# A change to a kernel

A Trainium2 kernel in raw Bass. Each change is traced through the code before it is run; then its result is given, and at the end why.

## The inputs

From the reference program:

~~~python
kernel_name = 'mk_seq_postln_d1_jaxref_r8_9f6494'
_drawn_inputs = setup_inputs
def setup_inputs(seed: int=0):
    np.random.seed(seed)
    _w = jnp.asarray
    def _L0_attn_setup():
        import jax, jax.numpy as jnp
        import numpy as np
        import math
        DIM = 128
        NUM_HEADS = 16
        HEAD_DIM = DIM // NUM_HEADS
        BATCH = 4
        SEQ = 512
        def _feature_map(x, R):
            x = x / math.sqrt(HEAD_DIM)
            proj = jnp.einsum('bhnd,dm->bhnm', x, R)
            sq_norm = jnp.sum(x * x, axis=-1, keepdims=True)
            return jnp.exp(proj - 0.5 * sq_norm)
        key = jax.random.key(seed)
        ks = jax.random.split(key, 10)
        s = 1.0 / math.sqrt(DIM)
        return {'x': jax.random.normal(ks[0], (BATCH, SEQ, DIM), dtype=jnp.float32), 'Wq': jax.random.normal(ks[1], (DIM, DIM), dtype=jnp.float32) * s, 'bq': jax.random.normal(ks[2], (DIM,), dtype=jnp.float32) * 0.01, 'Wk': jax.random.normal(ks[3], (DIM, DIM), dtype=jnp.float32) * s, 'bk': jax.random.normal(ks[4], (DIM,), dtype=jnp.float32) * 0.01, 'Wv': jax.random.normal(ks[5], (DIM, DIM), dtype=jnp.float32) * s, 'bv': jax.random.normal(ks[6], (DIM,), dtype=jnp.float32) * 0.01, 'Wo': jax.random.normal(ks[7], (DIM, DIM), dtype=jnp.float32) * s, 'bo': jax.random.normal(ks[8], (DIM,), dtype=jnp.float32) * 0.01, 'R': jax.random.normal(ks[9], (HEAD_DIM, HEAD_DIM), dtype=jnp.float32) * 0.4}
    _L0_attn_in = _L0_attn_setup()
    def _L0_ffn_setup():
        import jax, jax.numpy as jnp
        import numpy as np
        E, H, I, K = (8, 128, 256, 2)
        B, S = (4, 256)
        key = jax.random.key(seed)
        k1, k2, k3, k4 = jax.random.split(key, 4)
        x = jax.random.normal(k1, (B, S, H), dtype=jnp.float32)
        router_w = jax.random.uniform(k2, (E, H), dtype=jnp.float32, minval=-1.0, maxval=1.0) / np.sqrt(H).astype(np.float32)
        w13 = jax.random.normal(k3, (E, H, 2 * I), dtype=jnp.float32) * 0.02
        w2 = jax.random.normal(k4, (E, I, H), dtype=jnp.float32) * 0.02
        return {'x': x, 'router_w': router_w, 'w13': w13, 'w2': w2}
    _L0_ffn_in = _L0_ffn_setup()
    _d = {'L0_attn_x': _L0_attn_in['x'], 'L0_attn_Wq': _L0_attn_in['Wq'], 'L0_attn_bq': _L0_attn_in['bq'], 'L0_attn_Wk': _L0_attn_in['Wk'], 'L0_attn_bk': _L0_attn_in['bk'], 'L0_attn_Wv': _L0_attn_in['Wv'], 'L0_attn_bv': _L0_attn_in['bv'], 'L0_attn_Wo': _L0_attn_in['Wo'], 'L0_attn_bo': _L0_attn_in['bo'], 'L0_attn_R': _L0_attn_in['R'], 'L0_ffn_router_w': _L0_ffn_in['router_w'], 'L0_ffn_w13': _L0_ffn_in['w13'], 'L0_ffn_w2': _L0_ffn_in['w2']}
    _x0 = _d['L0_attn_x']
    _d['L0_attn_x'] = jax.random.normal(jax.random.fold_in(jax.random.key(seed), 1), (32, 256, 128), dtype=_x0.dtype)
    del _x0
    return _d
def setup_inputs(seed=0):
    import zlib
    import numpy as np
    out = dict(_drawn_inputs(seed))
    spreads = {}
    factors = {'L0_attn_bq': 8.0,
     'L0_attn_bk': 8.0,
     'L0_attn_bo': 8.0,
     'L0_ffn_router_w': 8.0,
     'L0_ffn_w13': 8.0,
     'L0_ffn_w2': 8.0}
    for name, (base, spread) in spreads.items():
        noise = np.random.default_rng([zlib.crc32(name.encode()), seed]).standard_normal(out[name].shape)
        drawn = base * np.exp(spread * noise) if base else spread * noise
        out[name] = jnp.asarray(drawn.astype(out[name].dtype))
    for name, factor in factors.items():
        out[name] = (out[name] * factor).astype(out[name].dtype)
    return out
~~~

## The kernel

This version passes the check below. Parts that the changes do not touch are left out, as marked.

~~~python
from contextlib import ExitStack
import numpy as np
import concourse.bass as bass
from concourse import mybir
ALU = mybir.AluOpType
ACT = mybir.ActivationFunctionType
F32 = mybir.dt.float32
F32R = mybir.dt.float32r
BF16 = mybir.dt.bfloat16
U32 = mybir.dt.uint32
I32 = mybir.dt.int32
AX_X = mybir.AxisListType.X
P = 128
DIM = 128
HEADS = 16
HEAD_DIM = DIM // HEADS
BATCHES, SEQ = 32, 256
TOKENS = BATCHES * SEQ
EXPERTS = 8
INNER = 256
TOP_K = 2
LN_EPS = 1e-5
GT = 4
GROUPS = TOKENS // (GT * P)
TILES = TOKENS // P
HALVES = 2
HALF_GROUPS = GROUPS // HALVES
CONSTANTS = 10
PAYLOAD = 4
ROW = DIM + PAYLOAD
CHOICES = TOP_K * TOKENS
HALF_CHOICES = CHOICES // HALVES
UNROLL = 12
BLOCKS = -(-(HALF_CHOICES // P + EXPERTS - 1) // UNROLL) * UNROLL
REGION = TOKENS // HALVES + P
HALF_ROWS = EXPERTS * REGION + UNROLL * P
FILLS = HALVES * (EXPERTS + UNROLL)
TURNS = HALVES * BLOCKS // UNROLL
LEAD = 4
HALF_PAIRS = HALF_GROUPS // 2
QUADS = HALF_GROUPS // 4
FIRST_PAIRS = TURNS // 2 + 1
def moe_kernel(nc, x, weights_fold, weights_rest, w13, w2, out):
    with ExitStack() as ctx:
        def sb(name, shape, dt=F32):
            return ctx.enter_context(nc.sbuf_tensor(name, shape, dt))
        def bank(name, shape, dt=F32):
            return ctx.enter_context(nc.psum_tensor(name, shape, dt))
        def sem(name):
            return ctx.enter_context(nc.semaphore(name))
        sorted_rows = nc.dram_tensor("sorted_rows", [HALVES * HALF_ROWS, ROW], F32, kind="Internal").ap()
        expert_out = nc.dram_tensor("expert_out", [CHOICES + FILLS * P, DIM], F32, kind="Internal").ap()
# ... lines 53 to 69 left out
        before = sb("before", [P, P], BF16)
# ... lines 71 to 86 left out
        x_all = sb("x_all", [P, TILES, DIM])
# ... lines 88 to 143 left out
        pair_in = sb("pair_in", [P, 4, 2, TOP_K, 2 * DIM])
        stats2 = sb("stats2", [P, 4, GT, 6])
        meanvar2 = sb("meanvar2", [P, 4, GT, 2])
        var_eps2 = sb("var_eps2", [P, 4, GT])
        rstd2 = sb("rstd2", [P, 4, GT])
        shift2 = sb("shift2", [P, 4, GT])
        B = [bank(f"bank{n}", [P, 512]) for n in range(8)]
# ... lines 151 to 158 left out
        pair_loaded = [sem(f"pair_loaded{b}") for b in range(4)]
        out_stored = sem("out_stored")
# ... lines 161 to 174 left out
        f_add, f_stat, f_mv, f_eps, f_rstd, f_shift, f_fin = (sem(n) for n in ("f_add", "f_stat", "f_mv", "f_eps", "f_rstd", "f_shift", "f_fin"))
        x_tok = x.rearrange("(n h) (p t) d -> n p h t d", n=GROUPS, h=2, t=2)
        def x_group(n):
            return x_all[:, n * GT:(n + 1) * GT, :].rearrange("p (h t) d -> p h t d", h=2)
        def live(g):
            return not isinstance(g, int) or 0 <= g < GROUPS
        def first(g):
            return isinstance(g, int) and g == 0
        def bc(ap, axis, shape):
            return ap.unsqueeze(axis).to_broadcast(shape)
        def constants_stand(eng):
            eng.wait_ge(c_dve, CONSTANTS)
        def known(eng, value):
            return value if isinstance(value, int) else eng.compute_val(value)
        def stage_a_turns(eng, turn):
            def straight(lo, hi, h):
                for i in range(lo, hi):
                    turn(i, h, i % 2)
            def pairs(lo, hi, h):
                with eng.Fori(lo, hi, 2) as i:
                    turn(i, h, lo % 2)
                    turn(i + 1, h, (lo + 1) % 2)
# ... lines 197 to 203 left out
        def _(sp):
# ... lines 205 to 218 left out
            def load_groups(lo, hi):
                with sp.Fori(lo, hi) as n:
                    group = x_tok[bass.ds(n, 1)].rearrange("n p h t d -> (n p) h t d")
                    constants_stand(sp)
                    sp.wait_ge(pe_xT, n)
                    sp.dma_start(x_in_v, group).then_inc(xg_in, 16)
            def fill(h):
                sp.wait_ge(fill_ready, h + 1)
                for s in scattered:
                    sp.wait_ge(s, (h + 1) * (16 * HALF_CHOICES // P // 2))
                starts = nc.values_load_multi_w_load_instructions(
                    fill_at[0:1, h, :], (mybir.EngineType.SP,), min_val=0, max_val=HALVES * HALF_ROWS - P,
                    skip_runtime_bounds_check_because="a region has a block's rows to spare")[1]
                for e in range(EXPERTS):
                    sp.dma_start(sorted_rows[bass.ds(starts[e], P), :], fill_rows[:, h * EXPERTS + e, :]
                                 ).then_inc(filled[h], 16)
            load_groups(3, 5)
            sp.wait_ge(fill_rows_ready, 1)
            for h in range(HALVES):
                lo = h * HALF_ROWS + EXPERTS * REGION
                dst = sorted_rows[lo:lo + UNROLL * P, :].rearrange("(u p) r -> p u r", p=P)
                sp.dma_start(dst, fill_rows[:, HALVES * EXPERTS + h * UNROLL:HALVES * EXPERTS + (h + 1) * UNROLL, :]
                             ).then_inc(dummy_out, 16)
            load_groups(5, GROUPS)
            fill(0)
            def load_turn(i):
                rows = nc.values_load_multi_w_load_instructions(
                    blk_row[0:1, bass.ds(i * UNROLL, UNROLL)], (mybir.EngineType.SP,),
                    min_val=0, max_val=HALVES * HALF_ROWS - P,
                    skip_runtime_bounds_check_because="a block lies in its expert's region or among the stand-ins")[1]
                for u in range(UNROLL):
                    if not (isinstance(i, int) and i == 0):
                        weighted = known(sp, (i - 1) * UNROLL + u + 1)
                        constants_stand(sp)
                        sp.wait_ge(d_yw, weighted)
                    sp.dma_start(blk_in[:, u, :], sorted_rows[bass.ds(rows[u], P), :]).then_inc(blk_loaded[u], 16)
            sp.wait_ge(dummy_out, 16 * HALVES)
            sp.wait_ge(table_ready, 1)
            sp.wait_ge(filled[0], 16 * EXPERTS)
            load_turn(0)
            with sp.Fori(1, 3) as i:
                load_turn(i)
            fill(1)
            with sp.Fori(3, TURNS // 2) as i:
                load_turn(i)
            sp.wait_ge(table_ready, 2)
            sp.wait_ge(filled[1], 16 * EXPERTS)
            load_turn(TURNS // 2)
            pair = expert_out[0:CHOICES, :].rearrange("(n h p t) d -> n p h (t d)", n=GROUPS, h=2, p=P)
            def load_pair(b, g, again):
                if again is not None:
                    read = known(sp, again)
                    constants_stand(sp)
                    sp.wait_ge(f_add, read)
                src = pair[g] if isinstance(g, int) else \
                    pair[bass.ds(g, 1)].rearrange("n p h e -> (n p) h e")
                sp.dma_start(pair_in[:, b, :, :, :].rearrange("p h a b -> p h (a b)"), src
                             ).then_inc(pair_loaded[b], 16)
            load_turn(FIRST_PAIRS)
            for u in range(UNROLL):
                sp.wait_ge(blk_stored[u], 16 * (TURNS // 2))
            load_pair(0, 0, None)
            load_pair(1, 1, None)
            with sp.Fori(1, HALF_PAIRS) as m:
                load_turn(FIRST_PAIRS + m)
                load_pair(0, 2 * m, 2 * m - 1)
                load_pair(1, 2 * m + 1, 2 * m)
            load_turn(TURNS - 1)
            for u in range(UNROLL):
                sp.wait_ge(blk_stored[u], 16 * TURNS)
            sp.wait_ge(f_add, HALF_GROUPS)
            with sp.Fori(QUADS, 2 * QUADS) as q:
                for b in range(4):
                    load_pair(b, 4 * q + b, 4 * q + b - 3)
            sp.wait_ge(out_stored, 16 * GROUPS)
        @block.gpsimd
        def _(pool):
            nc.gpsimd.memset(ident[:, :], 0.0).then_inc(c_pool, 1)
            nc.gpsimd.memset(before[:, :], 1.0).then_inc(c_pool, 1)
# ... lines 298 to 324 left out
            def turn(i, h, par):
                c, d = i - 2, i - 3
                def scatter(t, k):
                    pool.indirect_dma_start(
                        out=sorted_rows[:, :],
                        out_offset=bass.IndirectOffsetOnAxis(
                            ap=slots[:, 1 - par, t, k:k + 1], axis=0),
                        in_=rows_now[:, 1 - par, t, :],
                        in_offset=None).then_inc(scattered[1 - par], 16)
                if live(c):
                    pool.wait_ge(dv_eps, c + 1)
# ... lines 336 to 342 left out
                        scatter(t, 0)
                        scatter(t, 1)
            pool.wait_ge(c_dve, CONSTANTS)
            stage_a_turns(pool, turn)
            def inverse_std(b, g, again):
                if again is not None:
                    pool.wait_ge(f_fin, again)
                pool.wait_ge(f_eps, g + 1)
                nc.gpsimd.tensor_tensor(rstd2[:, b, :], var_eps2[:, b, :], minus_half[:, :],
                                        ALU.pow).then_inc(f_rstd, 1)
            def store_turn(i, m=None):
                for u in range(UNROLL):
                    if m is not None and u in (4, 8):
                        b = u // 4 - 1
                        inverse_std(b, 2 * m + b, None if isinstance(m, int) and m == 0 else 2 * m + b - 1)
                    read = known(pool, i * 2 + (1 if u < UNROLL // 2 else 2))
                    weighted = known(pool, i * UNROLL + u + 1)
                    constants_stand(pool)
                    pool.wait_ge(d_pay, read)
                    pool.wait_ge(d_yw, weighted)
                    pool.indirect_dma_start(
                        out=expert_out[:, :],
                        out_offset=bass.IndirectOffsetOnAxis(ap=blk_dst[:, u:u + 1], axis=0),
                        in_=blk_out[:, u, :], in_offset=None).then_inc(blk_stored[u], 16)
            with pool.Fori(0, FIRST_PAIRS) as i:
                store_turn(i)
# ... lines 369 to 371 left out
            store_turn(TURNS - 1)
            pool.wait_ge(f_fin, HALF_GROUPS)
            with pool.Fori(QUADS, 2 * QUADS) as q:
                for b in range(4):
                    inverse_std(b, 4 * q + b, 4 * q + b - 3)
        @block.scalar
        def _(act):
            act.wait_ge(c_pe, 2)
            nc.scalar.activation(wqrT[:, :], B[0][:, 0:P], ACT.Copy).then_inc(c_act, 1)
            nc.scalar.activation(wkrT[:, :], B[1][:, 0:P], ACT.Copy).then_inc(c_act, 1)
            nc.scalar.activation(bqr[:, :], B[0][:, P:P + 1], ACT.Copy).then_inc(c_act, 1)
            nc.scalar.activation(bkr[:, :], B[1][:, P:P + 1], ACT.Copy).then_inc(c_act, 1)
            act.wait_ge(rest_in, 16)
            nc.scalar.activation(router_s[:, :], router_in, ACT.Copy, scale=2.0).then_inc(c_act, 1)
            act.wait_ge(c_act, 5)
            def round_weights(experts):
                for e in experts:
                    nc.scalar.activation(w13_hi[:, e, :], w13_s[:, e, :], ACT.Copy, scale=2.0).then_inc(w13_h, 1)
            def turn(i, h, par):
                n, a, b, c = i + 1, i, i - 1, i - 2
                if live(a):
                    act.wait_ge(pe_q, a + 1)
                    nc.scalar.activation(q_sq[:, :], B[1][:, :], ACT.Square, bias=bq_s[:, :]).then_inc(ac_q2, 1)
                if live(b):
                    act.wait_ge(pe_kT, b + 1)
                    nc.scalar.activation(k_tok[:, :, :], B[3][:, :].rearrange("p (t d) -> p t d", t=GT),
                                         ACT.Copy).then_inc(ac_kT, 1)
                if live(a):
                    act.wait_ge(pe_k, a + 1)
                    nc.scalar.activation(k_sq[:, :], B[2][:, :], ACT.Square, bias=bk_s[:, :]).then_inc(ac_k2, 1)
                if live(c):
                    act.wait_ge(dv_shift, c + 1)
                    if not (isinstance(c, int) and c < 2):
                        act.wait_ge(scattered[par], (c - par) * (8 * TOP_K * GT))
                    for t in range(GT):
                        st = nc.scalar.activation(rows_now[:, par, t, 0:DIM], resid[:, t, :], ACT.Identity,
                                                  bias=shift[:, t:t + 1], scale=rstd[:, t:t + 1])
                    st.then_inc(ac_rows, 1)
                if live(a):
                    act.wait_ge(pe_fq, a + 1)
                    if not first(a):
                        act.wait_ge(pe_att, a)
                    nc.scalar.activation(q_feat[:, :], B[1][:, :], ACT.Exp, bias=bqr[:, :]).then_inc(ac_fq, 1)
                if live(c):
                    act.wait_ge(pe_x2T, c + 1)
                    nc.scalar.activation(x2T[:, :, :], B[6][:, :].rearrange("p (t d) -> p t d", t=GT),
                                         ACT.Copy).then_inc(ac_x2T, 1)
                if live(a):
                    act.wait_ge(pe_fk, a + 1)
                    nc.scalar.activation(k_feat[:, :], B[2][:, :], ACT.Exp, bias=bkr[:, :]).then_inc(ac_fk, 1)
                if live(b):
                    act.wait_ge(pe_attT, b + 1)
                    nc.scalar.activation(attnT[:, :, :], B[4][:, :].rearrange("p (t d) -> p t d", t=GT),
                                         ACT.Copy).then_inc(ac_attT, 1)
                if live(n):
                    act.wait_ge(pe_xT, n + 1)
                    nc.scalar.activation(xT[:, :], B[0][:, :], ACT.Copy).then_inc(ac_xT, 1)
                if live(c):
                    act.wait_ge(dv_gap, c + 1)
                    nc.scalar.activation(exp8[:, :, :], gap8[:, :, :], ACT.Exp).then_inc(ac_exp8, 1)
                if isinstance(i, int) and 0 <= i < 4:
                    act.wait_ge(w13_in, 16)
                    round_weights(range(i * EXPERTS // 4, (i + 1) * EXPERTS // 4))
            stage_a_turns(act, turn)
            def silu(j, u):
                act.wait_ge(d_h, j + 1)
                nc.scalar.activation(silu_g[:, u % 2, :], B[u % 2][:, 0:INNER], ACT.Silu).then_inc(d_silu, 1)
            def hidden_out(j, u):
                act.wait_ge(d_hT, j + 1)
                nc.scalar.activation(hiddenT[:, u % 2, :], B[2 + u % 2][:, 0:INNER], ACT.Copy).then_inc(d_hTc, 1)
            def round_x(j, u):
                act.wait_ge(d_xT, j + 1)
                nc.scalar.activation(blk_xT_hi[:, u % 2, :], B[4 + u % 2][:, 0:P], ACT.Copy).then_inc(d_xTh, 1)
            out_v = out.rearrange("(n h) (p t) d -> n p h t d", n=GROUPS, h=2, t=2)
            def finish(b, g):
                shifted = known(act, g + 1)
                constants_stand(act)
                act.wait_ge(f_shift, shifted)
                mine = x_all[:, bass.ds(g * GT, GT), :]
                for t in range(GT):
                    st = nc.scalar.activation(mine[:, t, :], mine[:, t, :], ACT.Identity,
                                              bias=shift2[:, b, t:t + 1], scale=rstd2[:, b, t:t + 1])
                st.then_inc(f_fin, 1)
                act.wait_ge(f_fin, g + 1)
                dst = out_v[g] if isinstance(g, int) else out_v[bass.ds(g, 1)].rearrange("n p h t d -> (n p) h t d")
                act.dma_start(dst, mine.rearrange("p (h t) d -> p h t d", h=2)).then_inc(out_stored, 16)
            def expert_turn(i, start, end, m=None):
                if start:
                    round_x(0, 0)
                    round_x(1, 1)
                for u in range(UNROLL):
                    j = i * UNROLL + u
                    silu(j, u)
                    if not (end and u >= UNROLL - 2):
                        round_x(j + 2, u)
                    if not (start and u == 0):
                        hidden_out(j - 1, (u - 1) % 2)
                    if m is not None and u in (UNROLL - 3, UNROLL - 1):
                        which = (u - UNROLL + 3) // 2
                        finish(which, 2 * m + which)
            expert_turn(0, True, False)
            with act.Fori(1, FIRST_PAIRS) as i:
                expert_turn(i, False, False)
            expert_turn(FIRST_PAIRS, False, False, 0)
            with act.Fori(1, HALF_PAIRS) as m:
                expert_turn(m + FIRST_PAIRS, False, False, m)
            expert_turn(TURNS - 1, False, True)
            hidden_out(TURNS * UNROLL - 1, 1)
            with act.Fori(QUADS, 2 * QUADS) as q:
                for b in range(4):
                    finish(b, 4 * q + b)
        @block.vector
        def _(dve):
            dve.wait_ge(c_pool, 8)
            hm = head_mask[:, :, :].rearrange("p h d -> p (h d)")
            nc.vector.tensor_scalar(neg_half_sum[:, :], hm, -0.5 / HEAD_DIM, None, ALU.mult).then_inc(c_dve, 1)
            nc.vector.tensor_copy(iota_e[:, :], iota_ei[:, :]).then_inc(c_dve, 1)
            nc.vector.tensor_copy(tok2_f[:, :], tok2_i[:, :]).then_inc(c_dve, 1)
            nc.vector.tensor_copy(region_f[:, :, :], region_i[:, :, :]).then_inc(c_dve, 1)
            nc.vector.tensor_copy(blk_f[:, :], blk_i[:, :]).then_inc(c_dve, 1)
            nc.vector.tensor_copy(blk_row_f[:, :, :], blk_row_i[:, :, :]).then_inc(c_dve, 1)
            nc.vector.tensor_copy(place[:, 0, GT, :], region_i[:, 0, :]).then_inc(c_dve, 1)
            nc.vector.tensor_copy(place[:, HALF_GROUPS + 1, GT, :], region_i[:, 1, :]).then_inc(c_dve, 1)
            nc.vector.tensor_copy(kv_den[:, 0, DIM:DIM + HEADS], head_mask[:, :, 0]).then_inc(c_dve, 1)
            nc.vector.tensor_copy(kv_den[:, 1, DIM:DIM + HEADS], head_mask[:, :, 0]).then_inc(c_dve, 1)
# ... lines 497 to 514 left out
            def turn(i, h, par):
                a, b, c, d = i, i - 1, i - 2, i - 3
                if live(c):
# ... lines 518 to 520 left out
                    else:
                        dve.wait_ge(x_in_b, 16 * (GROUPS - 3))
                    nc.vector.tensor_tensor(resid[:, :, :], B[5][:, :].rearrange("p (t d) -> p t d", t=GT),
                                            x_all[:, bass.ds(c * GT, GT), :], ALU.add).then_inc(dv_res, 1)
                    dve.wait_ge(dv_res, c + 1)
                    for t in range(GT):
                        st = nc.vector.bn_stats(stats[:, t, :], resid[:, t, :])
                    st.then_inc(dv_stat, 1)
                    constants_stand(dve)
                    dve.wait_ge(dv_stat, c + 1)
                    for t in range(GT):
                        st = nc.vector.bn_aggr(meanvar[:, t, :], stats[:, t, :])
                    st.then_inc(dv_mv, 1)
                    dve.wait_ge(dv_mv, c + 1)
                    nc.vector.tensor_scalar(var_eps[:, :], meanvar[:, :, 1], 4.0, 4.0 * LN_EPS,
                                            ALU.mult, ALU.add).then_inc(dv_eps, 1)
                if live(d):
                    dve.wait_ge(pe_place, d + 1)
                    nc.vector.tensor_tensor(
                        place[:, bass.ds(d + h + 1, 1), :, :].rearrange("p a t e -> p (a t) e"),
                        B[7][:, 64:64 + (GT + 1) * EXPERTS].rearrange("p (t e) -> p t e", e=EXPERTS),
                        place[:, bass.ds(d + h, 1), GT, :].to_broadcast([P, GT + 1, EXPERTS]),
                        ALU.add).then_inc(dv_place, 1)
                    dve.wait_ge(dv_place, d + 1)
                    nc.vector.tensor_tensor(
# ... lines 546 to 549 left out
                    with nc.allow_low_precision(reason="row numbers are whole and below 2**24"):
                        nc.vector.tensor_reduce(
                            slots[:, 1 - par, :, :].rearrange("p t k -> p k t"),
                            picked[:, :, :, :], AX_X, ALU.add).then_inc(dv_slot, 1)
                if live(c):
                    dve.wait_ge(pl_rstd, c + 1)
# ... lines 556 to 582 left out
                if live(c):
# ... lines 584 to 608 left out
                    dve.wait_ge(dv_wd, c + 1)
                    nc.vector.tensor_tensor(wden2[:, :], wden[:, :], exp8[:, :, 1], ALU.add).then_inc(dv_wd2, 1)
                    pay = rows_now[:, par, :, :]
                    nc.vector.tensor_copy(pay[:, :, DIM:DIM + 1], tok2_f[:, bass.ds(c * GT, GT)].unsqueeze(2))
# ... lines 613 to 616 left out
                    nc.vector.scalar_tensor_tensor(pay[:, :, DIM + 3:DIM + 4], exp8[:, :, 1:2], -1.0,
                                                   pay[:, :, DIM + 2:DIM + 3], ALU.add, ALU.mult).then_inc(dv_pay, 1)
                if isinstance(i, int) and i == GROUPS:
                    table_counts(0)
# ... lines 621 to 627 left out
            def table_counts(h):
# ... lines 629 to 632 left out
                dve.wait_ge(tb, n + 1)
                nc.vector.tensor_scalar(count_i[:, :], count_f[:, :], float(P - 1), None, ALU.add).then_inc(tb, 1)
                dve.wait_ge(tb, n + 2)
                nc.vector.tensor_scalar(nblk_i[:, :], count_i[:, :], P.bit_length() - 1, None,
# ... lines 637 to 640 left out
                nc.vector.tensor_tensor_scan(end_f[:, :], ones8[:, :], nblk_f[:, :], 0.0,
                                             ALU.mult, ALU.add).then_inc(tb, 1)
                nc.vector.tensor_scalar(skip_f[:, :], nblk_f[:, :], -float(P), float(REGION),
                                        ALU.mult, ALU.add).then_inc(tb, 1)
            def table_blocks(h):
                n = 9 * h
                dve.wait_ge(tb, n + 6)
                shape = [P, BLOCKS, EXPERTS]
                nc.vector.tensor_tensor(past[:, :, :], bc(end_f[:, :], 1, shape), bc(blk_f[:, :], 2, shape),
                                        ALU.is_le).then_inc(tb, 1)
                dve.wait_ge(tb, n + 7)
                nc.vector.tensor_tensor(past_skip[:, :, :], past[:, :, :], bc(skip_f[:, :], 1, shape),
                                        ALU.mult).then_inc(tb, 1)
                mine = slice(h * BLOCKS, (h + 1) * BLOCKS)
                nc.vector.tensor_reduce(blk_expert[:, mine], past[:, :, :], AX_X, ALU.add)
                dve.wait_ge(tb, n + 8)
                nc.vector.tensor_reduce(blk_skip[:, :], past_skip[:, :, :], AX_X, ALU.add).then_inc(tb, 1)
                dve.wait_ge(tb, n + 9)
                nc.vector.tensor_scalar(blk_expert_i[:, LEAD + h * BLOCKS:LEAD + (h + 1) * BLOCKS], blk_expert[:, mine], float(EXPERTS - 1), None, ALU.min)
                nc.vector.tensor_tensor(blk_row[:, mine], blk_skip[:, :], blk_row_f[:, h, :],
                                        ALU.add).then_inc(table_ready, 1)
            stage_a_turns(dve, turn)
            def xT_copy(j, u):
                dve.wait_ge(d_xTh, j + 1)
                nc.vector.tensor_tensor(blk_xT_lo[:, u % 2, :], B[4 + u % 2][:, 0:P],
                                        blk_xT_hi[:, u % 2, :].bitcast(F32), ALU.subtract).then_inc(d_xTc, 1)
            def gate_up(j, u):
                dve.wait_ge(d_silu, j + 1)
                nc.vector.tensor_tensor(hidden[:, u % 2, :], silu_g[:, u % 2, :], B[u % 2][:, INNER:2 * INNER],
                                        ALU.mult).then_inc(d_mul, 1)
            def weigh(j, u, again):
                dve.wait_ge(d_y, j + 1)
                if again is not None:
                    dve.wait_ge(blk_stored[u], again)
                nc.vector.scalar_tensor_tensor(blk_out[:, u, :], B[6 + u % 2][:, 0:DIM], blk_w[:, u:u + 1],
                                               blk_in[:, u, 0:DIM], ALU.mult, ALU.add).then_inc(d_yw, 1)
            def payload(i, part, start):
                s = slice(part * UNROLL // 2, (part + 1) * UNROLL // 2)
                for u in range(s.start, s.stop):
                    dve.wait_ge(blk_loaded[u], 16 * (i + 1))
                    if not start:
                        dve.wait_ge(blk_stored[u], 16 * i)
                nc.vector.tensor_tensor(is_second[:, s], blk_in[:, s, DIM + 1],
                                        blk_expert[:, bass.ds(i * UNROLL + s.start, UNROLL // 2)],
                                        ALU.is_equal).then_inc(d_chain, 1)
                dve.wait_ge(d_chain, (i * 2 + part) * 2 + 1)
                nc.vector.tensor_tensor(w_diff[:, s], is_second[:, s], blk_in[:, s, DIM + 3],
                                        ALU.mult).then_inc(d_chain, 1)
                nc.vector.tensor_tensor(blk_dst[:, s], is_second[:, s], blk_in[:, s, DIM], ALU.add)
                dve.wait_ge(d_chain, (i * 2 + part) * 2 + 2)
                nc.vector.tensor_tensor(blk_w[:, s], w_diff[:, s], blk_in[:, s, DIM + 2],
                                        ALU.add).then_inc(d_pay, 1)
            def pair_sum(b, g, loads):
                dve.wait_ge(pair_loaded[b], 16 * loads)
                pr = pair_in[:, b, :, :, :].rearrange("p h t (k d) -> p (h t) k d", k=TOP_K)
                nc.vector.tensor_tensor(x_all[:, bass.ds(g * GT, GT), :], pr[:, :, 0, :], pr[:, :, 1, :],
                                        ALU.add).then_inc(f_add, 1)
            def pair_stats(b, g):
                added = known(dve, g + 1)
                mine = x_all[:, bass.ds(g * GT, GT), :]
                constants_stand(dve)
                dve.wait_ge(f_add, added)
                for t in range(GT):
                    st = nc.vector.bn_stats(stats2[:, b, t, :], mine[:, t, :])
                st.then_inc(f_stat, 1)
            def pair_var(b, g):
                measured = known(dve, g + 1)
                constants_stand(dve)
                dve.wait_ge(f_stat, measured)
                for t in range(GT):
                    st = nc.vector.bn_aggr(meanvar2[:, b, t, :], stats2[:, b, t, :])
                st.then_inc(f_mv, 1)
                dve.wait_ge(f_mv, g + 1)
                nc.vector.tensor_scalar(var_eps2[:, b, :], meanvar2[:, b, :, 1], LN_EPS, None,
                                        ALU.add).then_inc(f_eps, 1)
            def pair_shift(b, g):
                dve.wait_ge(f_rstd, g + 1)
                nc.vector.scalar_tensor_tensor(shift2[:, b, :], meanvar2[:, b, :, 0], -1.0, rstd2[:, b, :],
                                               ALU.mult, ALU.mult).then_inc(f_shift, 1)
            def expert_turn(i, start, end, m=None):
                if start:
                    xT_copy(0, 0)
                    xT_copy(1, 1)
                for u in range(UNROLL):
                    j = i * UNROLL + u
                    gate_up(j, u)
                    if not (end and u >= UNROLL - 2):
                        xT_copy(j + 2, u)
                    if not (start and u < 2):
                        su = (u - 2) % UNROLL
                        again = None if (start or (u < 2 and isinstance(i, int) and i == 1)) else \
                            (16 * i if u >= 2 else 16 * (i - 1))
                        if su == 0:
                            dve.wait_ge(d_pay, 2 * i + 1)
                        elif su == UNROLL // 2:
                            dve.wait_ge(d_pay, 2 * i + 2)
                        weigh(j - 2, su, again)
                    if u == 1:
                        payload(i, 0, start)
                    if u == 1 + UNROLL // 2:
                        payload(i, 1, start)
                    if u == 3 and isinstance(i, int) and i == 1:
                        table_counts(1)
                    if u == 5 and isinstance(i, int) and i == 1:
                        table_blocks(1)
                    if m is not None:
                        b = 0 if u < 4 else 1
                        g = 2 * m + b
                        if u in (1, 4):
                            pair_sum(b, g, m + 1)
                        if u in (2, 5):
                            pair_stats(b, g)
                        if u in (3, 6):
                            pair_var(b, g)
                        if u in (8, 10):
                            b = (u - 8) // 2
                            pair_shift(b, 2 * m + b)
            expert_turn(0, True, False)
            expert_turn(1, False, False)
            with dve.Fori(2, FIRST_PAIRS) as i:
                expert_turn(i, False, False)
            expert_turn(FIRST_PAIRS, False, False, 0)
            with dve.Fori(1, HALF_PAIRS) as m:
                expert_turn(m + FIRST_PAIRS, False, False, m)
            expert_turn(TURNS - 1, False, True)
            weigh(TURNS * UNROLL - 2, UNROLL - 2, 16 * (TURNS - 1))
            weigh(TURNS * UNROLL - 1, UNROLL - 1, 16 * (TURNS - 1))
            def quad_turn(q, start):
                for b in range(4):
                    g = 4 * q + b
                    pair_sum(b, g, HALF_PAIRS + q - QUADS + 1 if b < 2 else q - QUADS + 1)
                    pair_stats(b, g)
                    if not (start and b == 0):
                        pair_shift((b - 1) % 4, g - 1)
                    pair_var(b, g)
            quad_turn(QUADS, True)
            with dve.Fori(QUADS + 1, 2 * QUADS) as q:
                quad_turn(q, False)
            pair_shift(3, GROUPS - 1)
        @block.tensor
        def _(pe):
            pe.wait_ge(c_dve, 11)
            nc.tensor.matmul(B[0][:, 0:P], wq_s[:, :], blk_r[:, :], start=True, stop=True)
            nc.tensor.matmul(B[0][:, P:P + 1], blk_r[:, :], bq_s[:, :], start=True, stop=True).then_inc(c_pe, 1)
            nc.tensor.matmul(B[1][:, 0:P], wk_s[:, :], blk_r[:, :], start=True, stop=True)
            nc.tensor.matmul(B[1][:, P:P + 1], blk_r[:, :], bk_s[:, :], start=True, stop=True).then_inc(c_pe, 1)
            pe.wait_ge(c_act, 5)
            pe.wait_ge(c_dve, 17)
            def turn(i, h, par):
                n, a, b, c, d = i + 1, i, i - 1, i - 2, i - 3
                if live(a):
                    pe.wait_ge(ac_xT, a + 1)
                    if not first(a):
                        pe.wait_ge(ac_fq, a)
                    nc.tensor.matmul(B[1][:, :], wqT_s[:, :], xT[:, :], start=True, stop=True).then_inc(pe_q, 1)
                if live(b):
                    pe.wait_ge(ac_fk, b + 1)
# ... lines 798 to 814 left out
                if live(a):
                    if not first(a):
                        pe.wait_ge(ac_fk, a)
                    nc.tensor.matmul(B[2][:, :], wkT_s[:, :], xT[:, :], start=True, stop=True).then_inc(pe_k, 1)
                if live(b):
                    pe.wait_ge(ac_kT, b + 1)
# ... lines 821 to 826 left out
                if live(a):
                    pe.wait_ge(ac_q2, a + 1)
                    nc.tensor.matmul(B[1][:, :], wqrT[:, :], xT[:, :], start=True, stop=False)
                    nc.tensor.matmul(B[1][:, :], neg_half_sum[:, :], q_sq[:, :], start=False, stop=True).then_inc(pe_fq, 1)
                    for t in range(GT):
                        mm = nc.tensor.matmul(B[0][:, t * P:(t + 1) * P], xT[:, t * P:(t + 1) * P], wvT_s[:, :],
# ... lines 833 to 851 left out
                if live(a):
                    pe.wait_ge(ac_k2, a + 1)
                    nc.tensor.matmul(B[2][:, :], wkrT[:, :], xT[:, :], start=True, stop=False)
                    nc.tensor.matmul(B[2][:, :], neg_half_sum[:, :], k_sq[:, :], start=False, stop=True).then_inc(pe_fk, 1)
                if live(b):
                    pe.wait_ge(dv_att, b + 1)
# ... lines 858 to 884 left out
            def experts_of(lo, count):
                return nc.values_load_multi_w_load_instructions(
                    blk_expert_i[0:1, bass.ds(lo + LEAD, count)], (mybir.EngineType.PE,),
                    min_val=0, max_val=EXPERTS - 1,
                    skip_runtime_bounds_check_because="the table holds a count of experts, at most the last")[1]
            def xT_blk(i, u, start):
                j = i * UNROLL + u
                pe.wait_ge(blk_loaded[u], 16 * (i + 1))
                if not start:
                    pe.wait_ge(d_xTc, j - 1)
                nc.tensor.transpose(B[4 + u % 2][:, 0:P], blk_in[:, u, 0:DIM], ident[:, :]).then_inc(d_xT, 1)
            def up(j, u, e, start):
                pe.wait_ge(d_xTc, j + 1)
                if not start:
                    pe.wait_ge(d_mul, j - 1)
                parts = [(blk_xT_hi, w13_hi), (blk_xT_hi, w13_lo), (blk_xT_lo, w13_hi)]
                for n, (rows, weights) in enumerate(parts):
                    mm = nc.tensor.matmul(B[u % 2][:, :], rows[:, u % 2, :],
                                          weights[:, bass.ds(e, 1), :].rearrange("p a i -> p (a i)"),
                                          start=(n == 0), stop=(n == 2))
                mm.then_inc(d_h, 1)
            def hidT(j, u, start):
                pe.wait_ge(d_mul, j + 1)
                if not start:
                    pe.wait_ge(d_hTc, j - 1)
                for c in range(2):
                    mm = nc.tensor.transpose(B[2 + u % 2][:, c * P:(c + 1) * P], hidden[:, u % 2, c * P:(c + 1) * P],
                                             ident[:, :])
                mm.then_inc(d_hT, 1)
            def down(j, u, e, start):
                pe.wait_ge(d_hTc, j + 1)
                if not start:
                    pe.wait_ge(d_yw, j - 1)
                for c in range(2):
                    mm = nc.tensor.matmul(B[6 + u % 2][:, 0:DIM], hiddenT[:, u % 2, c * P:(c + 1) * P],
                                          w2_s[:, bass.ds(e, 1), c, :].rearrange("p a d -> p (a d)"),
                                          start=(c == 0), stop=(c == 1))
                mm.then_inc(d_y, 1)
            def expert_turn(i, start, end):
                if start:
                    es = dict(zip(range(UNROLL), experts_of(0, UNROLL)))
                    xT_blk(0, 0, True)
                    xT_blk(0, 1, True)
                else:
                    es = dict(zip(range(-LEAD, UNROLL), experts_of(i * UNROLL - LEAD, LEAD + UNROLL)))
                for u in range(UNROLL):
                    j = i * UNROLL + u
                    up(j, u, es[u], start and u < 2)
                    if u < UNROLL - 2:
                        xT_blk(i, u + 2, False)
                    elif not end:
                        xT_blk(i + 1, u + 2 - UNROLL, False)
                    if not (start and u == 0):
                        hidT(j - 1, u + 1, start and u < 3)
                    if not (start and u < 2):
                        down(j - 2, u, es[u - 2], start and u < 4)
# ... lines 941 to 955 left out
def kernel(**inputs):
# ... lines 957 to 977 left out
    for name, a in laid.items():
        a = _np.ascontiguousarray(a)
        arrays[f"in_{name}"] = a
        args.append(nc.dram_tensor(f"in_{name}", a.shape, _mybir.dt.from_np(a.dtype), kind="ExternalInput").ap())
    args.append(nc.dram_tensor("out_0", (BATCHES, SEQ, DIM), _mybir.dt.float32, kind="ExternalOutput").ap())
# ... lines 983 to 986 left out
~~~

## The check

Each version is built for the chip and then run in the instruction-level simulator with its race detector on. The run must end, and the outputs must be finite and agree with the reference within bounds. A version can fail by a data race, a semaphore race, a deadlock, NaN or inf, wrong values, a read of memory that it has not written, or a refusal by the build. The simulator fills memory that was never written with NaN and refuses most reads of bytes that still belong to an earlier tile.

## Change 1, to the kernel above

~~~diff
--- before.py
+++ after.py
@@ -241,12 +241,25 @@
                              ).then_inc(dummy_out, 16)
             load_groups(5, GROUPS)
             fill(0)
-            def load_turn(i):
+            pair = expert_out[0:CHOICES, :].rearrange("(n h p t) d -> n p h (t d)", n=GROUPS, h=2, p=P)
+            def load_pair(b, g, again):
+                if again is not None:
+                    read = known(sp, again)
+                    constants_stand(sp)
+                    sp.wait_ge(f_add, read)
+                src = pair[g] if isinstance(g, int) else \
+                    pair[bass.ds(g, 1)].rearrange("n p h e -> (n p) h e")
+                sp.dma_start(pair_in[:, b, :, :, :].rearrange("p h a b -> p h (a b)"), src
+                             ).then_inc(pair_loaded[b], 16)
+            def load_turn(i, m=None):
                 rows = nc.values_load_multi_w_load_instructions(
                     blk_row[0:1, bass.ds(i * UNROLL, UNROLL)], (mybir.EngineType.SP,),
                     min_val=0, max_val=HALVES * HALF_ROWS - P,
                     skip_runtime_bounds_check_because="a block lies in its expert's region or among the stand-ins")[1]
                 for u in range(UNROLL):
+                    if m is not None and u == UNROLL - 3:
+                        for b in range(2):
+                            load_pair(b, 2 * m + b, None if isinstance(m, int) and m == 0 else 2 * m + b - 1)
                     if not (isinstance(i, int) and i == 0):
                         weighted = known(sp, (i - 1) * UNROLL + u + 1)
                         constants_stand(sp)
@@ -264,25 +277,11 @@
             sp.wait_ge(table_ready, 2)
             sp.wait_ge(filled[1], 16 * EXPERTS)
             load_turn(TURNS // 2)
-            pair = expert_out[0:CHOICES, :].rearrange("(n h p t) d -> n p h (t d)", n=GROUPS, h=2, p=P)
-            def load_pair(b, g, again):
-                if again is not None:
-                    read = known(sp, again)
-                    constants_stand(sp)
-                    sp.wait_ge(f_add, read)
-                src = pair[g] if isinstance(g, int) else \
-                    pair[bass.ds(g, 1)].rearrange("n p h e -> (n p) h e")
-                sp.dma_start(pair_in[:, b, :, :, :].rearrange("p h a b -> p h (a b)"), src
-                             ).then_inc(pair_loaded[b], 16)
-            load_turn(FIRST_PAIRS)
             for u in range(UNROLL):
                 sp.wait_ge(blk_stored[u], 16 * (TURNS // 2))
-            load_pair(0, 0, None)
-            load_pair(1, 1, None)
+            load_turn(FIRST_PAIRS, 0)
             with sp.Fori(1, HALF_PAIRS) as m:
-                load_turn(FIRST_PAIRS + m)
-                load_pair(0, 2 * m, 2 * m - 1)
-                load_pair(1, 2 * m + 1, 2 * m)
+                load_turn(FIRST_PAIRS + m, m)
             load_turn(TURNS - 1)
             for u in range(UNROLL):
                 sp.wait_ge(blk_stored[u], 16 * TURNS)
@@ -352,8 +351,8 @@
                                         ALU.pow).then_inc(f_rstd, 1)
             def store_turn(i, m=None):
                 for u in range(UNROLL):
-                    if m is not None and u in (4, 8):
-                        b = u // 4 - 1
+                    if m is not None and u in (4, 10):
+                        b = u // 10
                         inverse_std(b, 2 * m + b, None if isinstance(m, int) and m == 0 else 2 * m + b - 1)
                     read = known(pool, i * 2 + (1 if u < UNROLL // 2 else 2))
                     weighted = known(pool, i * UNROLL + u + 1)
@@ -443,19 +442,20 @@
                 act.wait_ge(d_xT, j + 1)
                 nc.scalar.activation(blk_xT_hi[:, u % 2, :], B[4 + u % 2][:, 0:P], ACT.Copy).then_inc(d_xTh, 1)
             out_v = out.rearrange("(n h) (p t) d -> n p h t d", n=GROUPS, h=2, t=2)
-            def finish(b, g):
-                shifted = known(act, g + 1)
-                constants_stand(act)
-                act.wait_ge(f_shift, shifted)
+            def finish_tile(b, g, t):
+                if t == 0:
+                    shifted = known(act, g + 1)
+                    constants_stand(act)
+                    act.wait_ge(f_shift, shifted)
                 mine = x_all[:, bass.ds(g * GT, GT), :]
-                for t in range(GT):
-                    st = nc.scalar.activation(mine[:, t, :], mine[:, t, :], ACT.Identity,
-                                              bias=shift2[:, b, t:t + 1], scale=rstd2[:, b, t:t + 1])
-                st.then_inc(f_fin, 1)
-                act.wait_ge(f_fin, g + 1)
-                dst = out_v[g] if isinstance(g, int) else out_v[bass.ds(g, 1)].rearrange("n p h t d -> (n p) h t d")
-                act.dma_start(dst, mine.rearrange("p (h t) d -> p h t d", h=2)).then_inc(out_stored, 16)
-            def expert_turn(i, start, end, m=None):
+                st = nc.scalar.activation(mine[:, t, :], mine[:, t, :], ACT.Identity,
+                                          bias=shift2[:, b, t:t + 1], scale=rstd2[:, b, t:t + 1])
+                if t == GT - 1:
+                    st.then_inc(f_fin, 1)
+                    act.wait_ge(f_fin, g + 1)
+                    dst = out_v[g] if isinstance(g, int) else out_v[bass.ds(g, 1)].rearrange("n p h t d -> (n p) h t d")
+                    act.dma_start(dst, mine.rearrange("p (h t) d -> p h t d", h=2)).then_inc(out_stored, 16)
+            def expert_turn(i, start, end, m=None, late=None):
                 if start:
                     round_x(0, 0)
                     round_x(1, 1)
@@ -466,20 +466,22 @@
                         round_x(j + 2, u)
                     if not (start and u == 0):
                         hidden_out(j - 1, (u - 1) % 2)
-                    if m is not None and u in (UNROLL - 3, UNROLL - 1):
-                        which = (u - UNROLL + 3) // 2
-                        finish(which, 2 * m + which)
+                    if m is not None and u >= 8:
+                        finish_tile(0, 2 * m, u - 8)
+                    if late is not None and 3 <= u < 7:
+                        finish_tile(1, late, u - 3)
             expert_turn(0, True, False)
             with act.Fori(1, FIRST_PAIRS) as i:
                 expert_turn(i, False, False)
             expert_turn(FIRST_PAIRS, False, False, 0)
             with act.Fori(1, HALF_PAIRS) as m:
-                expert_turn(m + FIRST_PAIRS, False, False, m)
-            expert_turn(TURNS - 1, False, True)
+                expert_turn(m + FIRST_PAIRS, False, False, m, 2 * m - 1)
+            expert_turn(TURNS - 1, False, True, None, HALF_GROUPS - 1)
             hidden_out(TURNS * UNROLL - 1, 1)
             with act.Fori(QUADS, 2 * QUADS) as q:
                 for b in range(4):
-                    finish(b, 4 * q + b)
+                    for t in range(GT):
+                        finish_tile(b, 4 * q + b, t)
         @block.vector
         def _(dve):
             dve.wait_ge(c_pool, 8)
@@ -690,19 +692,24 @@
                 dve.wait_ge(d_chain, (i * 2 + part) * 2 + 2)
                 nc.vector.tensor_tensor(blk_w[:, s], w_diff[:, s], blk_in[:, s, DIM + 2],
                                         ALU.add).then_inc(d_pay, 1)
-            def pair_sum(b, g, loads):
-                dve.wait_ge(pair_loaded[b], 16 * loads)
-                pr = pair_in[:, b, :, :, :].rearrange("p h t (k d) -> p (h t) k d", k=TOP_K)
-                nc.vector.tensor_tensor(x_all[:, bass.ds(g * GT, GT), :], pr[:, :, 0, :], pr[:, :, 1, :],
-                                        ALU.add).then_inc(f_add, 1)
-            def pair_stats(b, g):
-                added = known(dve, g + 1)
-                mine = x_all[:, bass.ds(g * GT, GT), :]
-                constants_stand(dve)
-                dve.wait_ge(f_add, added)
-                for t in range(GT):
-                    st = nc.vector.bn_stats(stats2[:, b, t, :], mine[:, t, :])
-                st.then_inc(f_stat, 1)
+            def pair_sum(b, g, loads, half):
+                if half == 0:
+                    dve.wait_ge(pair_loaded[b], 16 * loads)
+                pr = pair_in[:, b, half, :, :].rearrange("p t (k d) -> p t k d", k=TOP_K)
+                st = nc.vector.tensor_tensor(x_all[:, bass.ds(g * GT + 2 * half, 2), :],
+                                             pr[:, :, 0, :], pr[:, :, 1, :], ALU.add)
+                if half == 1:
+                    st.then_inc(f_add, 1)
+            def pair_stats(b, g, half):
+                if half == 0:
+                    added = known(dve, g + 1)
+                    constants_stand(dve)
+                    dve.wait_ge(f_add, added)
+                mine = x_all[:, bass.ds(g * GT + 2 * half, 2), :]
+                for t in range(2):
+                    st = nc.vector.bn_stats(stats2[:, b, 2 * half + t, :], mine[:, t, :])
+                if half == 1:
+                    st.then_inc(f_stat, 1)
             def pair_var(b, g):
                 measured = known(dve, g + 1)
                 constants_stand(dve)
@@ -717,7 +724,7 @@
                 dve.wait_ge(f_rstd, g + 1)
                 nc.vector.scalar_tensor_tensor(shift2[:, b, :], meanvar2[:, b, :, 0], -1.0, rstd2[:, b, :],
                                                ALU.mult, ALU.mult).then_inc(f_shift, 1)
-            def expert_turn(i, start, end, m=None):
+            def expert_turn(i, start, end, m=None, late=None):
                 if start:
                     xT_copy(0, 0)
                     xT_copy(1, 1)
@@ -744,32 +751,40 @@
                     if u == 5 and isinstance(i, int) and i == 1:
                         table_blocks(1)
                     if m is not None:
-                        b = 0 if u < 4 else 1
-                        g = 2 * m + b
-                        if u in (1, 4):
-                            pair_sum(b, g, m + 1)
-                        if u in (2, 5):
-                            pair_stats(b, g)
-                        if u in (3, 6):
-                            pair_var(b, g)
-                        if u in (8, 10):
-                            b = (u - 8) // 2
-                            pair_shift(b, 2 * m + b)
+                        g = 2 * m
+                        if u in (0, 2):
+                            pair_sum(0, g, m + 1, u // 2)
+                        if u in (3, 4):
+                            pair_stats(0, g, u - 3)
+                        if u == 5:
+                            pair_var(0, g)
+                        if u in (6, 8):
+                            pair_sum(1, g + 1, m + 1, u // 2 - 3)
+                        if u in (9, 10):
+                            pair_stats(1, g + 1, u - 9)
+                        if u == 11:
+                            pair_var(1, g + 1)
+                        if u == 7:
+                            pair_shift(0, g)
+                    if late is not None and u == 2:
+                        pair_shift(1, late)
             expert_turn(0, True, False)
             expert_turn(1, False, False)
             with dve.Fori(2, FIRST_PAIRS) as i:
                 expert_turn(i, False, False)
             expert_turn(FIRST_PAIRS, False, False, 0)
             with dve.Fori(1, HALF_PAIRS) as m:
-                expert_turn(m + FIRST_PAIRS, False, False, m)
-            expert_turn(TURNS - 1, False, True)
+                expert_turn(m + FIRST_PAIRS, False, False, m, 2 * m - 1)
+            expert_turn(TURNS - 1, False, True, None, HALF_GROUPS - 1)
             weigh(TURNS * UNROLL - 2, UNROLL - 2, 16 * (TURNS - 1))
             weigh(TURNS * UNROLL - 1, UNROLL - 1, 16 * (TURNS - 1))
             def quad_turn(q, start):
                 for b in range(4):
                     g = 4 * q + b
-                    pair_sum(b, g, HALF_PAIRS + q - QUADS + 1 if b < 2 else q - QUADS + 1)
-                    pair_stats(b, g)
+                    for half in range(2):
+                        pair_sum(b, g, HALF_PAIRS + q - QUADS + 1 if b < 2 else q - QUADS + 1, half)
+                    for half in range(2):
+                        pair_stats(b, g, half)
                     if not (start and b == 0):
                         pair_shift((b - 1) % 4, g - 1)
                     pair_var(b, g)
~~~

### Trace

1. The hunks in order.
 - SP: `load_pair` moves ahead of `load_turn`. `load_turn(i, m)` calls it at u=9 (`pair_in`, `pair_loaded[b]`, `f_add`).
 - SP: the `blk_stored[u]` wait moves before `load_turn(FIRST_PAIRS, 0)`, and the trailing pair loads go.
 - Pool: `inverse_std` for b=1 moves from u=8 to u=10.
 - ACT: `finish` becomes `finish_tile`, one tile per u. b=0 runs at u 8..11 and b=1 at u 3..6 of the next turn (`late`).
 - ACT's quad loop calls four tiles per group.
 - DVE: `pair_sum` and `pair_stats` are split in halves (`x_all`, `stats2`, `f_add`, `f_stat`).
 - DVE: the u positions are redistributed. `pair_shift(1)` runs at u=2 of the next turn, and `quad_turn` loops over halves.

2. Constants. GROUPS=16, HALF_GROUPS=8, BLOCKS=72, TURNS=12, HALF_PAIRS=4, QUADS=2, FIRST_PAIRS=7. Pair turns are 7, 8, 9, 10 for m=0..3, and turn 11 ends. Groups 0..7 are handled as 2m and 2m+1.

3. Does the moved `blk_stored` wait hang? SP now waits for 96 on every u after `load_turn(6)`. That load ends with `d_yw` ≥ 72, which `weigh(71)` gives at DVE turn 6, u=1. Pool then has payload and weight for all of turn 5, so its stores land. DVE turn 6 first needs block (7,0) for the `xT_copy(j + 2, u)` at u=10. Nothing turn 5's stores need comes from turn 7's loads, so the wait is met.

4. Do pair loads still follow half 0's expert stores? The removed block has the `blk_stored` waits and `f_add` inside `load_pair`. Both remain. Groups 0 and 1 are loaded after all u have 96, that is after turns 0..5. The order against `expert_out` holds. Turn 6's later scatters were already in flight beside these loads, and they belong to the second half's choices.

5. SP in the pair turns.
 - m=0: at u=9 of `load_turn(7,0)`, the u=8 load has waited for `d_yw` ≥ 81, from `weigh(80)` at DVE turn 6, u=10. Both pair loads go out with `again` None. DVE turn 7, u=0 waits `pair_loaded[0]` ≥ 16, and SP owes DVE nothing further first.
 - m=1: the u=8 load waits for 93, `weigh(92)` at DVE turn 7, u=10. Then `load_pair(0,2,1)` needs `f_add` ≥ 1 (turn 7, u=2) and `load_pair(1,3,2)` needs 2 (turn 7, u=8). Both are already past.
 - m=3: the values are 5 and 6, given by groups 4 and 5 in turn 9. `load_turn(11)` has m=None.
 No cycle appears. Blocks u 9..11 of turn 8 are loaded right afterwards. DVE needs block 9 at turn 8, u=7.

6. Is `pair_in` overwritten while half 0 of the sum still reads it? Only half 1 has `.then_inc(f_add, 1)`. Half 0 is an earlier VectorE instruction. The Trainium skill's PSUM page calls VectorE's queue strict FIFO, and the microarchitectural pipe flush precedes the next op, so the last instruction's completion covers the earlier one. `again` = g-1 for each b counts the slot's previous group. The slot is free when the DMA goes out.

7. Shapes of the halves. `pair_in[:, b, half, :, :]` is [128, 2, 256]. Rearranged with k=2 it is [128, 2, 2, 128]. The old index (h t) equals 2h+t, and the destination is `bass.ds(g * GT + 2 * half, 2)`. For g=3, halves 0 and 1 write tiles 12,13 and 14,15. At u in (0,2), `u // 2` is 0, 1. At (6,8), `u // 2 - 3` is 0, 1. All SBUF fp32, and all three operands agree in shape.

8. Does `bn_stats` read `x_all` too early? `pair_stats` half 0 waits `f_add` ≥ g+1, which comes after half 1 of the sum. Turn 8: group 2 sums at u=0,2, stats at 3,4 writing `stats2` tiles 0,1 then 2,3, var at 5. Group 3 does so at 6,8 / 9,10 / 11. `pair_var` waits `f_stat` ≥ g+1, raised only by half 1. The same-engine read-after-write has a semaphore in every link, one of the cures that the skill's VectorE page names.

9. Pool and DVE, b=0. At u=4 Pool has stored blocks 0..3 of the turn, needing `weigh(i,3)` at DVE u=5, which is issued ahead of `pair_var(0)` at that u. `f_eps` ≥ 2m+1 follows, then `f_rstd`. DVE asks for it at u=7. Could DVE block Pool in between? `payload(i,1)` at u=7 waits for turn i-1's stores, earlier in Pool's order.

10. Pool and DVE, b=1. At u=10, `b = u // 10` is 1. Pool has stored block 9, weighed at DVE u=11. `f_eps` ≥ 2m+2 comes from `pair_var(1)` at the same u=11, after it. DVE in turn i+1 passes u=0 and 1 with `blk_stored[10]`, `[11]` ≥ 16*i (turn i-1's stores) and `blk_stored[0..5]` ≥ 16*(i+1), all earlier than Pool's u=10. At u=2, `pair_shift(1, late)` waits `f_rstd` ≥ 2m+2. Pool also needs `f_fin` ≥ 2m there, whose source is the next step.

11. ACT order and `f_fin`. Group 0 at turn 7, u 8..11. Group 1 at turn 8, u 3..6. Group 2 at turn 8, u 8..11; and so on to group 7 at turn 11, u 3..6, so counts rise in group order. Pool turn 8 b=0 needs `f_fin` ≥ 1: given at turn 7, u=11. Its b=1 needs 2: turn 8, u=6, before Pool's u=10 finishes. ACT u=3 needs `f_shift` ≥ 2, issued at DVE turn 8, u=2; ACT u=8 needs 3, from DVE u=7. DVE u=2 and u=7 use `round_x` results of those same or earlier u, so ACT being held at u=3 or u=8 starves neither.

12. Is `shift2[1]` or `rstd2[1]` overwritten early, now that b=1's life spans a turn boundary? At turn 8, u=10, Pool writes `rstd2[1]` for group 3 after `f_fin` ≥ 2, so ACT's four tiles of group 1 are done. `shift2[1]` for group 3 is written at turn 9, u=2, behind `f_rstd` ≥ 4, which follows that wait. `shift2[0]` for group 2 is behind `f_rstd` ≥ 3, which follows `f_fin` ≥ 1.

13. And `meanvar2[1]`, `var_eps2[1]`? Group 3's `pair_var` is at turn 8, u=11. Group 1's last reader on DVE is `pair_shift` at turn 8, u=2, and Pool's read of `var_eps2[1]` is behind the `f_rstd` wait there. For b=0, `pair_shift` at u=7 precedes the next turn's u=5.

14. Tail. Turn 11: DVE shifts group 7 at u=2, ACT finishes it at u 3..6, and both are python ints, a case `finish_tile` keeps with `out_v[g]`. Pool waits `f_fin` ≥ 8 before the quads. Quad loads: `pair_loaded[0]` ≥ 16*(4+1)=80 matches four pair loads and one quad load. `pair_loaded[2]` ≥ 16. `load_pair(0,12,9)` follows group 8's sum. `pair_shift` of g carries `f_fin` ≥ g-3, the slot's last user in a four-slot ring. `out_stored` still gets 16 increments of 16: one DMA per group, only at t=3.

15. In the expert turns the four activations of a group now have other ACT work between them. Only tile 0 waits on `f_shift`; later tiles follow it in the same queue. The DMA waits `f_fin` ≥ g+1, raised by tile 3, the last in FIFO order. In-place writes to `x_all` touch only that group, which DVE has finished measuring.

16. Builder matters. No new buffer. `late` = 2*m-1 is an expression of the same kind as `2 * m + b - 1`, and `known` wraps it on ACT's `f_shift` wait. More offset expressions live through the turn on ACT and DVE; register allocation cannot be judged from the printed lines. The Pool's `store_turn` calls with m (lines 369 to 371) are left out and unchanged.

17. Weighing. No hang, overwritten slot or miscounted semaphore was found. The riskiest new access is Pool's `rstd2[1]` write while ACT is still spreading group 2m-1's tiles over u 3..6; `pool.wait_ge(f_fin, again)` with `again` = 2m closes it. The remaining doubt is register pressure. The forecast is a pass.

Verdict before the run: it passes the check (chance of passing: 87 in 100).

### Result

The version passed the check.

## Why change 1 passed

A near version deadlocked:

~~~text
DeadlockException: Deadlock detected!
simulate(): machine quiescent with 20 timeline(s) still parked — deadlock:
  core 0 I-1642: parked on SemWait { wait: SyncWait { sync_type: semaphore, id: 208, ant_name: Some("d_yw"), wait_mode: sem_ge_reg, wait_value: None, wait_reg: Some("Pool_tmp_1636") }, receive_overhead_ns: 8 }
  core 0 I-2466: parked on SemWait { wait: SyncWait { sync_type: semaphore, id: 201, ant_name: Some("d_hT"), wait_mode: sem_ge_imm, wait_value: Some(86), wait_reg: None }, receive_overhead_ns: 8 }
[cut]
~~~

From that version to this one:

~~~diff
--- before.py
+++ after.py
@@ -242,5 +242,15 @@
             load_groups(5, GROUPS)
             fill(0)
-            def load_turn(i):
+            pair = expert_out[0:CHOICES, :].rearrange("(n h p t) d -> n p h (t d)", n=GROUPS, h=2, p=P)
+            def load_pair(b, g, again):
+                if again is not None:
+                    read = known(sp, again)
+                    constants_stand(sp)
+                    sp.wait_ge(f_add, read)
+                src = pair[g] if isinstance(g, int) else \
+                    pair[bass.ds(g, 1)].rearrange("n p h e -> (n p) h e")
+                sp.dma_start(pair_in[:, b, :, :, :].rearrange("p h a b -> p h (a b)"), src
+                             ).then_inc(pair_loaded[b], 16)
+            def load_turn(i, m=None):
                 rows = nc.values_load_multi_w_load_instructions(
                     blk_row[0:1, bass.ds(i * UNROLL, UNROLL)], (mybir.EngineType.SP,),
@@ -248,4 +258,7 @@
                     skip_runtime_bounds_check_because="a block lies in its expert's region or among the stand-ins")[1]
                 for u in range(UNROLL):
+                    if m is not None and u == UNROLL - 3:
+                        for b in range(2):
+                            load_pair(b, 2 * m + b, None if isinstance(m, int) and m == 0 else 2 * m + b - 1)
                     if not (isinstance(i, int) and i == 0):
                         weighted = known(sp, (i - 1) * UNROLL + u + 1)
@@ -265,23 +278,9 @@
             sp.wait_ge(filled[1], 16 * EXPERTS)
             load_turn(TURNS // 2)
-            pair = expert_out[0:CHOICES, :].rearrange("(n h p t) d -> n p h (t d)", n=GROUPS, h=2, p=P)
-            def load_pair(b, g, again):
-                if again is not None:
-                    read = known(sp, again)
-                    constants_stand(sp)
-                    sp.wait_ge(f_add, read)
-                src = pair[g] if isinstance(g, int) else \
-                    pair[bass.ds(g, 1)].rearrange("n p h e -> (n p) h e")
-                sp.dma_start(pair_in[:, b, :, :, :].rearrange("p h a b -> p h (a b)"), src
-                             ).then_inc(pair_loaded[b], 16)
-            load_turn(FIRST_PAIRS)
             for u in range(UNROLL):
                 sp.wait_ge(blk_stored[u], 16 * (TURNS // 2))
-            load_pair(0, 0, None)
-            load_pair(1, 1, None)
+            load_turn(FIRST_PAIRS, 0)
             with sp.Fori(1, HALF_PAIRS) as m:
-                load_turn(FIRST_PAIRS + m)
-                load_pair(0, 2 * m, 2 * m - 1)
-                load_pair(1, 2 * m + 1, 2 * m)
+                load_turn(FIRST_PAIRS + m, m)
             load_turn(TURNS - 1)
             for u in range(UNROLL):
~~~

The delicate place is VectorE's first pair sum, now at u=0 of turn 7. `pair_sum(0, g, m + 1, u // 2)` waits for `pair_loaded[0]` ≥ 16 before VectorE reaches `weigh(83)` at u=1.

The near version issued `load_pair(0, 0, None)` only after all of `load_turn(FIRST_PAIRS)`. Its u=11 load waits for `d_yw` ≥ 6·12+12 = 84, which only `weigh(83)` supplies. SP waits for VectorE and VectorE for SP.

The message fits. The parked `d_hT` wait of 86 is ScalarE's `hidden_out(85)`. That needs `gate_up(85)` at u=1, while VectorE stands in u=0. The parked Pool wait on `d_yw` is likely for the store of block 83. The cut message does not print the SP and VectorE waits.

In the passing version `if m is not None and u == UNROLL - 3:` issues both pair loads ahead of the u=9 load. SP has then waited only for `d_yw` ≥ 81, from `weigh(80)` at turn 6, u=10. For m=1 it has waited for 93, from turn 7, u=10, and `f_add` 1 and 2 come from turn 7.

The `blk_stored` wait stands before `load_turn(FIRST_PAIRS, 0)`, so the pair loads still follow the first half's stores. The deciding rule, in-order waits forming a cycle, comes from the code; the message confirms the hang.

On a chip. No chip run of this version is shown, and a pass in the simulator leaves that open.

The trace in hindsight. The forecast was right. Step 5 decided it: 81 for m=0, 93 for m=1, and `f_add` already given. One phrase in it is false: "Blocks u 9..11 of turn 8 are loaded right afterwards". The u=10 and u=11 loads wait for `d_yw` ≥ 95 and 96, from `weigh` at turn 8, u=0 and u=1. The u=11 load therefore follows the first half sum, so it must come behind `load_pair(0,2,1)`; the trace never says so. Step 17 names a different access as riskiest, though its closing line holds. Step 6 draws completion of the earlier half from the pipe flush, while the skill warns that this flush is not a data-visibility fence. The pass settles the register-pressure doubt of step 16 for the build. Steps 9 to 12 and 14 rest on Pool's `store_turn` calls with m, which stand in the left-out lines 369 to 371; only step 16 says that they are not printed.

To carry over. When a consumer's wait moves to an earlier point in its engine's order, check that the awaited DMA is issued before any wait in the issuing queue that only a later instruction of that consumer can meet.
